# A change to a kernel

A Trainium2 kernel in Tile. Each change is traced through the code before it is run; then its result is given, and at the end why.

## The kernel

This version passes the check below. Parts that the changes do not touch are left out, as marked.

~~~python
import math
from contextlib import ExitStack
import concourse.bass as bass
import concourse.tile as tile
from concourse import mybir
from concourse._compat import with_exitstack
F32 = mybir.dt.float32
BF16 = mybir.dt.bfloat16
U32 = mybir.dt.uint32
I32 = mybir.dt.int32
AF = mybir.ActivationFunctionType
ALU = mybir.AluOpType
AX = mybir.AxisListType
ET = mybir.EngineType
P = 128
# ... lines 16 to 42 stand in the diff
    tc: tile.TileContext,
    x: bass.AP,
    w_lat: bass.AP,
    w_le3: bass.AP,
    expert_w: bass.AP,
    basis: bass.AP,
    golay_t: bass.AP,
    square: bass.AP,
    orders: bass.AP,
    rows: bass.AP,
    out: bass.AP,
):
    nc = tc.nc
    E = x.shape[-1]
    H = E // 2
    NE = expert_w.shape[0]
    L = w_lat.shape[2] - NE
    KC = E // P
    TPT = 4
    BLK = TPT * P
    xf = x.rearrange("b s e -> (b s) e")
    of = out.rearrange("b s e -> (b s) e")
    N = xf.shape[0]
    NT = N // P
    NB = N // BLK
    EPS = 1e-5
# ... lines 69 to 82 stand in the diff
    w_sb = const.tile([P, NE, KC, E], F32, name="w_sb")
    p1 = ExitStack()
    front = p1.enter_context(tc.tile_pool(name="front", bufs=2))
    xin = p1.enter_context(tc.tile_pool(name="xin", bufs=5))
    work = p1.enter_context(tc.tile_pool(name="work", bufs=2))
    sp = p1.enter_context(tc.tile_pool(name="sp", bufs=1))
    small = p1.enter_context(tc.tile_pool(name="small", bufs=3))
    mid = p1.enter_context(tc.tile_pool(name="mid", bufs=1))
    p1c = p1.enter_context(tc.tile_pool(name="p1c", bufs=1))
    cs = p1c.tile([P, X + Q], F32, name="cs")
    cd = p1c.tile([P, X + Q], F32, name="cd")
    cm = p1c.tile([P, 2, X + H], F32, name="cm")
    negb = p1c.tile([P, L], F32, name="negb")
# ... lines 96 to 114 stand in the diff
        nc.sync.dma_start(
            out=xt, in_=xf[b * BLK : (b + 1) * BLK, :].rearrange("(p j) e -> p j e", p=P)
        )
        return xt
    def rsqrt_ops(pool, var, n: int, name: str, to):
# ... lines 120 to 122 left out
        ops = [
            lambda: nc.vector.tensor_scalar(v, var(), EPS, None, ALU.add),
            lambda: nc.vector.tensor_scalar(
                y.bitcast(I32), v.bitcast(I32), -0.5, 1597463007.0, ALU.mult, ALU.add
            ),
        ]
        for i in range(3):
            ops += [
                lambda: nc.vector.tensor_mul(t, y, y),
                lambda: nc.vector.scalar_tensor_tensor(t, t, -0.5, v, ALU.mult, ALU.mult),
# ... lines 133 to 169 left out
    def constants():
        v, g = nc.vector, nc.gpsimd
        ki = sp.tile([P, KC], I32, name="ki")
        g.iota(ki[:, 0:2], pattern=[[2, 2]], base=0, channel_multiplier=4)
        g.iota(ki[:, 2:4], pattern=[[2 * P, 2]], base=1, channel_multiplier=2)
        g.iota(tok, pattern=[[BLK, NB], [1, TPT]], base=0, channel_multiplier=TPT)
        kf = sp.tile([P, KC], F32, name="kf")
        v.tensor_copy(kf, ki)
        kr = sp.tile([P, KC], F32, name="kr")
        v.tensor_scalar(kr, kf, -1.0, float(E), ALU.mult, ALU.add)
        st.ka = sp.tile([P, KC], F32, name="ka")
        v.tensor_tensor(st.ka, kf, kr, ALU.min)
        v.tensor_scalar(st.ka, st.ka, 1.0 / E, 1e-8, ALU.mult, ALU.add)
        st.lx = sp.tile([P, len(scales)], F32, name="lx_sb")
        for i, x_ in enumerate(lx):
# ... lines 185 to 191 stand in the diff
        v.memset(eps, EPS)
        for r in recs:
            v.memset(r, 0.0)
            v.memset(bits_of(r)[:, :, L : L + 1], 1.0)
    def clear_lists():
        nc.gpsimd.memset(zero, 0)
        nl = NPAIR * N // P // 512
        nc.gpsimd.dma_start(
            out=lists.rearrange("(p a n) o -> p a (n o)", p=P, a=nl),
            in_=zero.unsqueeze(1).to_broadcast([P, nl, 512]),
        )
    def setup():
        v = nc.vector
        hst = sp.tile([P, 2, 6], F32, name="hd_st")
        mv = sp.tile([P, 2, 2], F32, name="hd_mv")
        r = sp.tile([P, 2], F32, name="hd_r")
# ... lines 208 to 219 left out
        cnt = sp.tile([P, len(scales)], F32, name="cnt")
# ... lines 221 to 243 left out
        den = n * sum(x_ * x_ for x_ in lx) - sum(lx) ** 2
# ... lines 245 to 263 left out
        ph = sp.tile([P, KC], F32, name="ph")
# ... lines 265 to 277 left out
        for c in range(KC):
            n_ = Q if c < 2 else H
# ... lines 280 to 302 left out
        pw = ps_g.tile([P, 512], F32, name="pg")[:, 0 : KC * L].rearrange(
            "p (c n) -> p c n", n=L
        )
# ... lines 306 to 321 left out
    def setup_code():
        v = nc.vector
        term = sp.tile([96, E], BF16, name="term")
        ops = [
# ... lines 326 to 330 left out
            lambda: v.tensor_scalar(wh[:, 0:H], wl[:, 0:H], 0.5, None, ALU.mult),
# ... lines 332 to 334 left out
        for k in (1, 2):
            ops += [
# ... lines 337 to 342 left out
        ops += [
            lambda: v.tensor_scalar(negb, bel_r, -1.0, None, ALU.mult),
            lambda: v.tensor_copy(ht_b, ht),
            lambda: v.tensor_copy(ident_b, ident),
            lambda: v.tensor_copy(tri_b, tri),
# ... lines 348 to 355 stand in the diff
    NG = NT // GT
    AHEAD_S, AHEAD_L = 11, 17
    PBUFS = AHEAD_S + 1
    PAIRED = NT - 4 * GT
    rounds = [(t, 2 * GT) for t in range(0, PAIRED, 2 * GT)]
    rounds += [(t, GT) for t in range(PAIRED, NT - GT, GT)]
    rounds += [(NT - GT, TPT), (NT - TPT, TPT)]
    xts = {}
    ps_t = p1.enter_context(tc.tile_pool(name="ps_t", bufs=2, space=PSUM))
    ps_g = p1.enter_context(tc.tile_pool(name="ps_g", bufs=2, space=PSUM))
    ps_y = p1.enter_context(tc.tile_pool(name="ps_y", bufs=2, space=PSUM))
    pys = [ps_y.tile([P, 2, 512], F32, name=f"py{i}", bufs=1) for i in range(2)]
# ... lines 368 to 379 stand in the diff
        return rec.bitcast(BF16)[:, :, BITS : BITS + 32]
    groups = [Group() for _ in range(NG)]
    for s in range(NG):
        groups[s].rec = recs[(s // 2) % 3][:, (s % 2) * GT : (s % 2 + 1) * GT, :]
    st = Group()
    ps, pms, pmts, ybs = {}, {}, {}, {}
    def total(g: int):
        k, j = groups[g // GT], g % GT
        if j == 0:
            k.sum = small.tile([P, GT], F32, name="sum")
# ... lines 390 to 392 left out
        ps[g] = front.tile([P, H], F32, name="pp", bufs=PBUFS)
        nc.vector.scalar_tensor_tensor(
            ps[g], xr[:, 0:H], 1.0, xr[:, H:E], ALU.mult, ALU.add,
            accum_out=k.sum[:, j : j + 1],
# ... lines 397 to 406 left out
    def spread(g: int):
        k, j = groups[g // GT], g % GT
        no = small.tile([P, E], BF16, name="no", bufs=2)
        nc.scalar.activation(
            no, xts[g // TPT][:, g % TPT, :], AF.Square, bias=k.sum[:, j : j + 1],
            scale=-float(E), accum_out=k.sq2[:, j : j + 1],
        )
    def scale(s: int):
# ... lines 415 to 442 left out
    def transpose(g: int):
        pm = pms.pop(g)
        pt = ps_t.tile([P, KC, P], F32, name="pt")
        for c in range(KC):
            nc.tensor.transpose(pt[:, c, :], pm[c // 2][:, c % 2 * P : (c % 2 + 1) * P], ident)
        pmts[g] = front.tile([P, KC, P], F32, name="pmt", bufs=2)
        nc.scalar.copy(pmts[g], pt)
# ... lines 450 to 457 left out
        py = pys[g % 2]
# ... lines 459 to 475 left out
    def take_ex(b: int, first: int = 0, past: int = TPT):
# ... lines 477 to 480 left out
        elif a + first == 0:
            k.wide = front.tile([P, 2 * GT, X], F32, name="ex")
# ... lines 483 to 485 left out
    def code(s: int):
# ... lines 487 to 492 left out
        def turn_bits(h):
            if h == 0:
                k.bt = small.tile([L, GT, P], BF16, name="bt", bufs=2)
            pg = ps_g.tile([P, 512], F32, name="pg")[0:L].rearrange("l (j t) -> l j t", t=P)
# ... lines 497 to 501 left out
        def syndrome():
            k.pg = ps_g.tile([P, 512], F32, name="pg")[:, 0 : GT * 12].rearrange(
# ... lines 504 to 535 left out
    def route(n: int):
        t0, S = rounds[n]
        SN = [P, S, NE]
        st = Group()
        def new(name, shape, dt=F32):
            full = [P, {S: 2 * GT}.get(shape[1], shape[1])] + list(shape[2:])
            made = small.tile(full, dt, name=name, bufs=4 if name == "dst" else 1)
            return made[:, 0 : shape[1]]
        def wide(a):
            return a.unsqueeze(2).to_broadcast(SN)
        rv = rev.unsqueeze(1).to_broadcast(SN)
        v = nc.vector
        def begin():
# ... lines 549 to 555 stand in the diff
            v.tensor_tensor(st.pb, st.ex[:, :, L:X], wide(st.mx), ALU.subtract)
            nc.scalar.activation(st.pb, st.pb, AF.Exp)
        def total():
            st.sm = new("sm", [P, S])
            v.tensor_reduce(st.sm, st.pb, AX.X, ALU.add)
        def largest(src, hot):
            def b():
# ... lines 563 to 569 stand in the diff
                v.tensor_tensor(getattr(st, hot), rv, wide(st.at), ALU.is_equal)
            return [b, lambda: v.tensor_mul(st.eq, st.eq, rv), d, e]
        def rest():
            st.pr = new("pr", SN)
            v.scalar_tensor_tensor(
                st.pr, st.hot1, -1e30, st.ex[:, :, L:X], ALU.mult, ALU.add
            )
        def second():
            st.mx = new("m", [P, S])
            v.tensor_reduce(st.mx, st.pr, AX.X, ALU.max)
        final = n + 1 == len(rounds)
        ops = [begin] if final else [begin, shift]
        ops += largest(lambda: st.ex[:, :, L:X], "hot1")
        if final:
            ops += [shift]
        ops += [rest, second] + largest(lambda: st.pr, "hot2")
# ... lines 586 to 604 stand in the diff
        def pair(d, at):
            if d == 1:
                st.oh = new("oh", [P, S, NPAIR], BF16)
            v.tensor_mul(
                st.oh[:, :, at : at + NE - d], st.sel[:, :, 0 : NE - d], st.sel[:, :, d:NE]
            )
        at = 0
        for d in range(1, NE):
            ops.append(lambda d=d, at=at: pair(d, at))
            at += NE - d
        A = S // 4
        def quads():
            st.q4 = small.tile([P, 4, NPAIR], BF16, name="q4", bufs=1)[:, 0:A]
            with nc.allow_low_precision("counts up to 4"):
                v.tensor_reduce(
                    st.q4, st.oh.rearrange("p (a b) k -> p a k b", b=4), AX.X, ALU.add
                )
        def rank():
            pr = ps_g.tile([P, 512], F32, name="pg")[:, 0 : S * NPAIR]
            pr = st.pk = pr.rearrange("p (s k) -> p s k", k=NPAIR)
# ... lines 625 to 652 left out
        def place():
            st.pl = new("pl", [P, S, NPAIR])
            v.tensor_mul(st.pl, st.pk, st.oh)
        def where():
            st.dst = new("dst", [P, S], I32)
            with nc.allow_low_precision("whole numbers"):
                v.tensor_reduce(st.dst, st.pl, AX.X, ALU.add)
        def scatter(j):
            dma = nc.gpsimd.indirect_dma_start(
                out=lists,
                out_offset=bass.IndirectOffsetOnAxis(ap=st.dst[:, j : j + 1], axis=0),
                in_=tok[:, t0 + j : t0 + j + 1],
                in_offset=None,
                bounds_check=NPAIR * N - 1,
                oob_is_err=False,
            )
            tc.declare_no_dep(dma.ins, group="lists", reason="rows of their own")
            tc.add_to_no_dep_group("lists", dma.ins)
# ... lines 671 to 680 stand in the diff
        ranks += [more, lambda: v.tensor_add(cum, cum, st.mo)]
        if final:
            return ops + [None, rank, quads] + ranks + [None] + chances + weights
        ops += [quads, None, rank] + chances + weights
        ops += [lambda: put_records(t0, S)] if t0 + GT < NT else []
        return ops + ranks
    def load_expert(e: int):
# ... lines 688 to 764 stand in the diff
            done = 0
            while routes and done < n:
                op = routes.pop(0)
                if op is None:
                    return
                op()
                done += 1
        def throw(n):
            for _ in range(min(n, len(scatters))):
                scatters.pop(0)()
        def steps(ops, n):
            for _ in range(min(n, len(ops))):
                ops.pop(0)()
# ... lines 778 to 786 stand in the diff
        totals, spreads = list(range(GT, NT)), list(range(GT, NT))
        for g in range(-2, NT):
            if (g + AHEAD_L) % TPT == 0 and 4 <= (g + AHEAD_L) // TPT < NB:
                xts[(g + AHEAD_L) // TPT] = load_block((g + AHEAD_L) // TPT)
            if g == 2:
# ... lines 792 to 796 left out
            if g == NT - 1:
                take_ex(NB - 1, 0, TPT - 1)
            if g + 2 < NT:
                fold(g + 2)
            level()
            steps(scales, 1)
# ... lines 803 to 814 left out
            if g % GT == 1 and g > 1:
                now = code(g // GT - 1)
# ... lines 817 to 821 left out
            if now:
                now.pop(0)()
            if g < PAIRED:
                push(4)
            elif g < NT - TPT:
                push(7)
            else:
                for _ in range(3):
# ... lines 830 to 832 left out
        bits, turn_a, turn_b, syndrome, correct = last
        assert not routes and not scales
        routes += route(len(rounds) - 1)
        push(99)
        push(99)
# ... lines 838 to 875 stand in the diff
            out_offset=None,
            in_=src,
            in_offset=bass.IndirectOffsetOnAxis(ap=idx, axis=0),
# ... lines 879 to 996 stand in the diff
            in_=k.x,
            in_offset=None,
            bounds_check=N - 1,
            oob_is_err=False,
# ... lines 1001 to 1065 stand in the diff
    L0_attn_b_el,
    L0_attn_W_le,
    L0_attn_b_le,
    L0_ffn_router_w,
    L0_ffn_expert_weights,
):
    import numpy as np
    import concourse.bacc as bacc
    from concourse.bass_utils import run_bass_kernel_spmd
    E = L0_attn_x.shape[-1]
    N = L0_attn_x.shape[0] * L0_attn_x.shape[1]
    NE = L0_ffn_expert_weights.shape[0]
    k = np.arange(E)
    turn = 2.0 * np.pi * ((k[:, None] * k[None, :]) % E) / E
    basis = ((np.cos(turn) + np.sin(turn)) / np.sqrt(E)).astype(np.float32)
    basis = np.concatenate([basis[k::n, : E // 2] for k, n in ((0, 4), (2, 4), (1, 2))])
# ... lines 1082 to 1085 left out
    golay_t = np.zeros((24, 12), np.float32)
    golay_t[:12] = [[float(v) for v in r] for r in words]
    golay_t[12:] = np.eye(12)
    square = np.stack([np.eye(P), np.triu(np.ones((P, P)), 1)], axis=1).astype(np.float32)
    w_lat = np.concatenate([np.asarray(L0_attn_W_el), np.asarray(L0_ffn_router_w).T], axis=1)
    w_lat = w_lat.reshape(E // P, P, -1).transpose(1, 0, 2)
# ... lines 1092 to 1116 stand in the diff
        "w_lat": w_lat,
        "w_le3": w_le3.reshape(96, E),
        "expert_w": L0_ffn_expert_weights,
        "basis": basis,
        "golay_t": golay_t,
        "square": square,
        "orders": orders,
        "rows": rows.astype(np.float32),
    }
    arrays = {f"in_{n}": np.ascontiguousarray(a) for n, a in arrays.items()}
    nc = bacc.Bacc("TRN2", target_bir_lowering=False, num_devices=1)
    args = [
        nc.dram_tensor(n, a.shape, mybir.dt.from_np(a.dtype), kind="ExternalInput").ap()
        for n, a in arrays.items()
    ]
    out = nc.dram_tensor("out", L0_attn_x.shape, F32, kind="ExternalOutput").ap()
# ... lines 1133 to 1136 left out
~~~

## The check

Each version is built for the chip and then run in the instruction-level simulator with its race detector on. The run must end, and the outputs must be finite and agree with the reference within bounds. A version can fail by a data race, a semaphore race, a deadlock, NaN or inf, wrong values, a read of memory that it has not written, or a refusal by the build. The simulator fills memory that was never written with NaN and refuses most reads of bytes that still belong to an earlier tile. Tile gives a tile its slot at its first write; tiles of one tag take their slots in the order in which the code first writes them, while other ready work may be reordered; a deadlock over slots is found when the kernel is built. The race detector takes semaphore waits and drains, with what follows from them, as order. Queue order serves between TensorE's matmuls and transposes, except in the row-tile case below; on another engine it does not order a compute instruction's write after an earlier compute instruction's read, whatever the distance. It also counts as data races, when nothing orders them, two engines on one PSUM bank and 32-partition quadrant, reads included; two matmuls from different row tiles of one tiling mode into one bank and quadrant; and two Pool instructions in which different Q7 cores both read or both write the same 16 partitions, the cores being counted from each operand's start partition. A wait on an engine's compute instruction covers its earlier compute instructions. Most reads of SBUF or PSUM bytes last written under another tensor's name are refused, padding included.

## Change 1, to the kernel above

~~~diff
--- before.py
+++ after.py
@@ -16,27 +16,11 @@
 PSUM = bass.MemoryType.PSUM
 DRAM = bass.MemoryType.DRAM
 NPAIR = 28
-RING = 16
 META = 28
 BITS = 24
 IN_RANGE = "worked out on the chip from counts that add up to the number of tokens"
-def pair_path(ne=8):
-    pairs = [(a, b) for a in range(ne) for b in range(a + 1, ne)]
-    path, used = [(0, 1)], {(0, 1)}
-    def go():
-        if len(path) == len(pairs):
-            return True
-        for p in pairs:
-            if p not in used and set(p) & set(path[-1]):
-                path.append(p)
-                used.add(p)
-                if go():
-                    return True
-                path.pop()
-                used.discard(p)
-        return False
-    assert go()
-    return path
+def pairs_of(ne=8):
+    return [(a, a + d) for d in range(1, ne) for a in range(ne - d)]
 @with_exitstack
 def kernel_body(
     ctx: ExitStack,
@@ -69,14 +53,16 @@
     X = L + NE
     Q = E // 4
     WY = X + H
-    NI = 2 * NT + NPAIR - 1
-    NIP = (NI + 3) // 4 * 4
+    NREST = NPAIR - 1
+    NPURE = NT - NREST
+    NITEM = 2 * NREST + NE - 1
     const = ctx.enter_context(tc.tile_pool(name="const", bufs=1))
     bt = ctx.enter_context(tc.tile_pool(name="bt", bufs=1))
     dram = ctx.enter_context(tc.tile_pool(name="dram", bufs=1, space=DRAM))
     lists = dram.tile([NPAIR * N, 1], I32, name="lists")
     recd = dram.tile([N, META], F32, name="recd")
     yd = dram.tile([N, E], F32, name="yd")
+    ed = dram.tile([NITEM * P, E], F32, name="ed")
     ident = const.tile([P, P], F32, name="ident")
     ident_b = const.tile([P, P], BF16, name="ident_b")
     wle3 = const.tile([96, E], BF16, name="wle3")
@@ -96,19 +82,24 @@
     tri = p1c.tile([P, P], F32, name="tri")
     tri_b = p1c.tile([P, P], BF16, name="tri_b")
     ones_b = p1c.tile([P, P], BF16, name="ones_b")
+    ones_f = p1c.tile([1, P], F32, name="ones_f")
     iota_e = p1c.tile([P, NE], F32, name="iota_e")
     cum = p1c.tile([P, NPAIR], BF16, name="cum")
     tok = p1c.tile([P, NT], I32, name="tok")
     eps = p1c.tile([P, 1], F32, name="eps")
-    ord_sb = p1c.tile([NPAIR, 3 * NPAIR], F32, name="ord_sb")
+    NR = 6 * NPAIR + 2 * NPAIR
+    ord_sb = p1c.tile([NPAIR, orders.shape[1]], F32, name="ord_sb")
+    upto_o = ord_sb[:, 0:NPAIR]
+    uptoid_o = ord_sb[:, 0 : 2 * NPAIR]
+    at = 2 * NPAIR
+    len_o = ord_sb[:, at : at + 2 * NE]
+    at += 2 * NE
+    rows_o = ord_sb[:, at : at + 4 * NR].rearrange("p (a n) -> p a n", a=4)
     row_sb = p1c.tile([P, rows.shape[0]], F32, name="row_sb")
     base_r = row_sb[:, 0:NPAIR]
-    dbase_r = row_sb[:, NPAIR : 2 * NPAIR]
-    mem_r = row_sb[:, 2 * NPAIR : (2 + NE) * NPAIR].rearrange("p (e k) -> p e k", e=NE)
-    at = (2 + NE) * NPAIR
-    cnt_r = row_sb[:, at : at + 512]
-    upto_r = row_sb[:, at + 512 : at + 512 + NE * NE].rearrange("p (a b) -> p a b", a=NE)
-    bel_r = row_sb[:, at + 512 + NE * NE :]
+    steplo_r = row_sb[:, NPAIR : 2 * NPAIR]
+    stephi_r = row_sb[:, 2 * NPAIR : 3 * NPAIR]
+    bel_r = row_sb[:, 3 * NPAIR :]
     ht_b = p1c.tile([L, 12], BF16, name="ht_b")
     def load_block(b: int):
         xt = xin.tile([P, TPT, E], F32, name="xt")
@@ -185,7 +176,7 @@
             v.memset(st.lx[:, i : i + 1], x_)
         v.memset(ones_b, 1.0)
         v.memset(cum, 0.0)
-        v.memset(wring, 0.0)
+        v.memset(ones_f, 1.0)
         for e in range(NE):
             v.memset(iota_e[:, e : e + 1], float(e))
         v.tensor_scalar(rev, iota_e, -1.0, float(NE), ALU.mult, ALU.add)
@@ -348,8 +339,6 @@
             lambda: v.tensor_copy(base_b, base_r[0:1, :]),
             lambda: v.tensor_copy(tf, ti),
             lambda: v.tensor_copy(qf, qi),
-            lambda: v.tensor_scalar(vi, vi, 16 * RING - 1, None, ALU.bitwise_and),
-            lambda: v.tensor_scalar(ve, vi, -NONE, None, ALU.add),
         ]
         return ops
     GT = 2 * TPT
@@ -368,12 +357,9 @@
     recs = [p1c.tile([P, 2 * GT, META], F32, name=f"rec{i}") for i in range(3)]
     rev = p1c.tile([P, NE], F32, name="rev")
     base_b = p1c.tile([1, NPAIR], BF16, name="base_b")
-    ti = mid.tile([P, 2], I32, name="ti")
-    tf = mid.tile([P, 2], F32, name="tf")
-    qi = mid.tile([P, NT], I32, name="qi")
-    vi = mid.tile([P, NE], I32, name="vi")
-    ve = mid.tile([P, NE], BF16, name="ve")
-    NONE = 16.0 * ((NT - 1) % RING) + NE
+    ti = mid.tile([P, 1], I32, name="ti")
+    tf = mid.tile([P, 1], F32, name="tf")
+    qi = mid.tile([P, NITEM], I32, name="qi")
     class Group:
         pass
     def bits_of(rec):
@@ -549,7 +535,7 @@
             s, j = t0 // GT, t0 % GT
             st.ex = (groups[s].wide if t0 < PAIRED else groups[s].ex)[:, j : j + S]
             st.rec = recs[(t0 // (2 * GT)) % 3][:, t0 % (2 * GT) : t0 % (2 * GT) + S, :]
-            st.mx = new("mx", [P, S])
+            st.mx = st.m1 = new("mx", [P, S])
             v.tensor_reduce(st.mx, st.ex[:, :, L:X], AX.X, ALU.max)
         def shift():
             st.pb = new("pb", SN)
@@ -563,7 +549,8 @@
                 st.eq = new("eq", SN)
                 v.tensor_tensor(st.eq, src(), wide(st.mx), ALU.is_equal)
             def d():
-                st.at = new("at", [P, S])
+                st.at = new("at" + hot, [P, S])
+                setattr(st, "at" + hot, st.at)
                 v.tensor_reduce(st.at, st.eq, AX.X, ALU.max)
             def e():
                 setattr(st, hot, new(hot, SN))
@@ -586,19 +573,19 @@
         def chosen():
             st.sel = new("sel", SN, BF16)
             v.tensor_add(st.sel, st.hot1, st.hot2)
-        def probs():
-            st.sp = new("sp", SN)
-            v.tensor_mul(st.sp, st.pb, st.sel)
-        def norm_of():
+        def behind():
+            st.p2 = new("p2", [P, S])
+            v.tensor_tensor(st.p2, st.mx, st.m1, ALU.subtract)
+            nc.scalar.activation(st.p2, st.p2, AF.Exp)
+        def den_of():
             st.den = new("den", [P, S])
-            v.tensor_reduce(st.den, st.sp, AX.X, ALU.add)
-        ops += [chosen]
+            v.tensor_add(st.den, st.sm, st.p2)
+        ops += [chosen, behind]
         chances = [
             total,
             lambda: v.reciprocal(st.sm, st.sm),
-            lambda: v.tensor_mul(st.pb, st.pb, wide(st.sm)),
-            probs,
-            norm_of,
+            lambda: v.tensor_mul(st.p2, st.p2, st.sm),
+            den_of,
             lambda: v.tensor_scalar(st.den, st.den, 1e-6, None, ALU.add),
             lambda: v.reciprocal(st.den, st.den),
         ]
@@ -671,10 +658,26 @@
         def more():
             st.mo = small.tile([P, NPAIR], F32, name="mo", bufs=1)
             v.tensor_reduce(st.mo, st.q4.rearrange("p a k -> p k a"), AX.X, ALU.add)
+        def weigh():
+            st.w1 = new("w1", [P, S])
+            v.tensor_mul(st.w1, st.sm, st.den)
+            st.w2 = new("w2", [P, S])
+            v.tensor_mul(st.w2, st.p2, st.den)
+        def biases():
+            v.tensor_mul(st.sm, st.sm, st.w1)
+            v.tensor_mul(st.p2, st.p2, st.w2)
+        def swap():
+            st.lo = new("lo", [P, S])
+            v.tensor_tensor(st.lo, st.athot1, st.athot2, ALU.is_gt)
+            v.tensor_sub(st.den, st.w1, st.w2)
         weights = [
-            lambda: v.tensor_mul(st.rec[:, :, 0:NE], st.sp, wide(st.den)),
-            lambda: v.tensor_mul(st.sp, st.sp, st.rec[:, :, 0:NE]),
-            lambda: v.tensor_reduce(st.rec[:, :, 9], st.sp, AX.X, ALU.add),
+            weigh,
+            biases,
+            lambda: v.tensor_add(st.rec[:, :, 9], st.sm, st.p2),
+            swap,
+            lambda: v.tensor_mul(st.lo, st.lo, st.den),
+            lambda: v.tensor_add(st.rec[:, :, 0], st.w2, st.lo),
+            lambda: v.tensor_sub(st.rec[:, :, 1], st.w1, st.lo),
         ]
         ranks = [None, place, where]
         ranks += [lambda: scatters.extend(lambda j=j: scatter(j) for j in range(S))]
@@ -688,77 +691,126 @@
         nc.sync.dma_start(
             out=w_sb[:, e, :, :], in_=expert_w[e].rearrange("(c p) o -> p c o", p=P)
         )
-    G = 16
-    addrs = {}
-    qf = bt.tile([P, NT], F32, name="qf")
-    begin = bt.tile([P, NPAIR], F32, name="begin")
-    step = bt.tile([P, NPAIR], F32, name="step")
-    woff = bt.tile([1, NIP], I32, name="woff")
-    slot = bt.tile([1, NIP], I32, name="slot")
-    wcol = bt.tile([1, NIP], I32, name="wcol")
-    wring = bt.tile([P, RING * 16], F32, name="wring")
+    qf = bt.tile([P, NITEM], F32, name="qf")
+    toks = bt.tile([P, NPURE], I32, name="toks")
+    woff = bt.tile([1, 2 * P], I32, name="woff")
+    ioff = bt.tile([1, 64], I32, name="ioff")
+    row_r = bt.tile([P, NR], F32, name="row_r")
+    adr_i = bt.tile([P, NITEM], I32, name="adr_i")
+    adr_r = bt.tile([P, 3, NREST], I32, name="adr_r")
     md = Group()
-    def bounds_a():
+    MAGIC = 8388608.0
+    def floors(to, src, shift):
+        nc.vector.tensor_scalar(to, src, shift, 1.0 / P, ALU.add, ALU.mult)
+        nc.vector.tensor_scalar(to, to, MAGIC, -MAGIC, ALU.add, ALU.add)
+    def whole_a():
         pc = ps_g.tile([P, 512], F32, name="pg")[0:NPAIR, 0:P]
         nc.tensor.matmul(pc, cum, ones_b, start=True, stop=True)
+        md.full = mid.tile([NPAIR, P], F32, name="full")
+        floors(md.full, pc, 0.5 - P / 2)
         md.cnt = mid.tile([NPAIR, P], F32, name="cntk")
         nc.vector.tensor_copy(md.cnt, pc)
-    def bounds_b():
-        po = ps_g.tile([P, 512], F32, name="pg")[:, 0 : 3 * NPAIR]
-        nc.tensor.matmul(po, md.cnt, ord_sb, start=True, stop=True)
-        nc.vector.tensor_copy(begin, po[:, 0:NPAIR])
-        md.off = mid.tile([P, 2 * NPAIR], F32, name="off")
-        nc.vector.tensor_copy(md.off, po[:, NPAIR:])
-        nc.vector.tensor_sub(step, dbase_r, md.off[:, NPAIR:])
-    def place_q(t: int, room):
-        cmp = room[:, 0 : G * NPAIR].rearrange("p (g k) -> p g k", k=NPAIR)
-        jump = room[:, G * NPAIR : G * (NPAIR + 1)]
+    def whole_b():
+        po = ps_g.tile([P, 512], F32, name="pg")[:, 0 : 2 * NPAIR]
+        nc.tensor.matmul(po, md.full, uptoid_o, start=True, stop=True)
+        f = mid.tile([P, NPAIR], F32, name="upto_f")
+        nc.vector.tensor_copy(f, po[:, 0:NPAIR])
+        step = mid.tile([P, NPAIR], F32, name="step")
+        nc.vector.tensor_scalar(step, po[:, NPAIR:], -1.0, float(NT), ALU.mult, ALU.add)
+        scr = mid.tile([P, NPAIR], F32, name="scr")
+        at = mid.tile([P, 3], F32, name="at3")
+        for i, st_ in enumerate((step, steplo_r, stephi_r)):
+            nc.vector.scalar_tensor_tensor(
+                scr, f, tf, st_, ALU.is_le, ALU.mult, accum_out=at[:, i : i + 1]
+            )
+        idx = mid.tile([P, 1], I32, name="idx")
+        nc.vector.tensor_add(idx, at[:, 0:1], tf)
+        md.tt = mid.tile([P, P], I32, name="tt")
+        nc.gpsimd.indirect_dma_start(
+            out=md.tt[0:NPURE, :],
+            out_offset=None,
+            in_=lists.rearrange("(r c) o -> r (c o)", c=P),
+            in_offset=bass.IndirectOffsetOnAxis(ap=idx[0:NPURE, :], axis=0),
+            bounds_check=NPAIR * N // P - 1,
+            oob_is_err=False,
+        )
+        pi = ps_g.tile([P, 512], F32, name="pg")[0:1, 0 : 2 * P]
+        for h in range(2):
+            nc.tensor.matmul(
+                pi[:, h * P : (h + 1) * P], at[:, 1 + h : 2 + h], ident, start=True, stop=True
+            )
+        for h in range(2):
+            nc.vector.tensor_scalar(
+                woff[:, h * P : (h + 1) * P], pi[:, h * P : (h + 1) * P], float(h), None, ALU.add
+            )
+    def whole_c():
+        tf_ = mid.tile([P, P], F32, name="ttf")
+        nc.vector.tensor_copy(tf_[0:NPURE, :], md.tt[0:NPURE, :])
+        pt = ps_g.tile([P, 512], F32, name="pg")[:, 0:NPURE]
+        nc.tensor.transpose(pt, tf_[0:NPURE, :], ident[0:NPURE, 0:NPURE])
+        nc.vector.tensor_copy(toks, pt)
+    def rest_a():
+        ph = ps_g.tile([P, 512], F32, name="pg")[0:NPAIR, 0:P]
+        nc.tensor.matmul(ph, upto_o, md.full, start=True, stop=True)
+        md.h = mid.tile([NPAIR, P], F32, name="h")
+        nc.vector.tensor_scalar(md.h, ph, float(NPURE), None, ALU.min)
+    def rest_b():
+        pl = ps_g.tile([P, 512], F32, name="pg")[0:NE, 0:P]
+        nc.tensor.matmul(pl, len_o[:, 0:NE], md.cnt, start=True, stop=False)
+        nc.tensor.matmul(pl, len_o[:, NE:], md.h, start=False, stop=True)
+        md.c = mid.tile([NE, P], F32, name="c")
+        floors(md.c, pl, P / 2 - 0.5)
+    def rest_c():
+        pr = ps_g.tile([P, 512], F32, name="pg")[:, 0:NR]
+        nc.tensor.matmul(pr, md.cnt, rows_o[:, 0, :], start=True, stop=False)
+        nc.tensor.matmul(pr, md.h, rows_o[:, 1, :], start=False, stop=False)
+        nc.tensor.matmul(pr, md.c, rows_o[0:NE, 2, :], start=False, stop=False)
+        nc.tensor.matmul(pr, ones_f, rows_o[0:1, 3, :], start=False, stop=True)
+        nc.vector.tensor_copy(row_r, pr)
+    SEG = NE * (NE - 1)
+    first_r = row_r[:, 0:NPAIR]
+    first_i = row_r[:, 4 * NPAIR : 4 * NPAIR + SEG]
+    step_i = row_r[:, 4 * NPAIR + SEG :]
+    GI = 8
+    def item_adr(j: int, room):
+        n = min(GI, NITEM - j)
+        cmp = room[:, 0 : n * SEG].rearrange("p (g k) -> p g k", k=SEG)
+        jump = room[:, GI * SEG : GI * SEG + n]
         nc.vector.tensor_tensor(
             cmp,
-            qf[:, t : t + G].unsqueeze(2).to_broadcast([P, G, NPAIR]),
-            begin.unsqueeze(1).to_broadcast([P, G, NPAIR]),
+            qf[:, j : j + n].unsqueeze(2).to_broadcast([P, n, SEG]),
+            first_i.unsqueeze(1).to_broadcast([P, n, SEG]),
             ALU.is_ge,
         )
-        nc.vector.tensor_mul(cmp, cmp, step.unsqueeze(1).to_broadcast([P, G, NPAIR]))
+        nc.vector.tensor_mul(cmp, cmp, step_i.unsqueeze(1).to_broadcast([P, n, SEG]))
         nc.vector.tensor_reduce(jump, cmp, AX.X, ALU.add)
-        addrs[t // G] = bt.tile([P, G], I32, name="addr", bufs=2)
-        nc.vector.tensor_add(addrs[t // G], jump, qf[:, t : t + G])
-    def takes_a():
-        end = md.off[:, 0:NPAIR]
-        lo = mid.tile([P, NPAIR], F32, name="lo")
-        nc.vector.tensor_scalar(lo, begin, tf[:, 0:1], None, ALU.max)
-        hi = mid.tile([P, NPAIR], F32, name="hi")
-        nc.vector.tensor_scalar(hi, end, tf[:, 1:2], None, ALU.min)
-        nc.vector.tensor_tensor(lo, lo, hi, ALU.is_lt)
-        use = mid.tile([P, NE, NPAIR], F32, name="use")
-        nc.vector.tensor_mul(use, mem_r, lo.unsqueeze(1).to_broadcast([P, NE, NPAIR]))
-        md.takes = mid.tile([P, NE], F32, name="takes")
-        nc.vector.tensor_reduce(md.takes, use, AX.X, ALU.max)
-        takes_b = mid.tile([P, NE], BF16, name="takes_b")
-        nc.vector.tensor_copy(takes_b, md.takes)
-        md.pn = ps_g.tile([P, 512], F32, name="pg")[:, 0:NE]
-        nc.tensor.matmul(md.pn, tri_b, takes_b, start=True, stop=True)
-    def takes_b():
-        first = mid.tile([P, 1], F32, name="first")
-        nc.vector.tensor_reduce(first, md.pn, AX.X, ALU.add)
-        md.num = mid.tile([P, NE], F32, name="num")
-        run = mid.tile([P, NE, NE], F32, name="run")
-        nc.vector.tensor_mul(
-            run, upto_r, md.takes.unsqueeze(1).to_broadcast([P, NE, NE])
-        )
-        nc.vector.tensor_reduce(md.num, run, AX.X, ALU.add)
-        nc.vector.scalar_tensor_tensor(
-            md.num, md.num, first, md.takes, ALU.add, ALU.mult
-        )
-        md.pi = ps_g.tile([P, 512], F32, name="pg")[0:1, 0:NIP]
-    def takes_c(e: int):
-        hot = mid.tile([P, NIP], BF16, name="hot", bufs=3)
-        nc.vector.tensor_scalar(hot, cnt_r[:, 0:NIP], md.num[:, e : e + 1], None, ALU.is_equal)
-        nc.tensor.matmul(md.pi, ve[:, e : e + 1], hot, start=(e == 0), stop=(e == NE - 1))
-    def takes_d():
-        nc.vector.tensor_scalar(wcol, md.pi, NONE, None, ALU.add)
-        nc.vector.tensor_scalar(woff, wcol, NE - 1, None, ALU.bitwise_and)
-        nc.vector.tensor_scalar(slot, wcol, 4, None, ALU.logical_shift_right)
+        nc.vector.tensor_add(adr_i[:, j : j + n], jump, qf[:, j : j + n])
+    def item_experts(room):
+        cmp = room[0:1, 0 : NITEM * (NE - 1)].rearrange("p (g k) -> p g k", k=NE - 1)
+        starts = first_i.rearrange("p (e k) -> p e k", e=NE)[0:1, 1:, 0]
+        nc.vector.tensor_tensor(
+            cmp,
+            qf[0:1, :].unsqueeze(2).to_broadcast([1, NITEM, NE - 1]),
+            starts.unsqueeze(1).to_broadcast([1, NITEM, NE - 1]),
+            ALU.is_ge,
+        )
+        with nc.allow_low_precision("whole numbers"):
+            nc.vector.tensor_reduce(ioff[:, 0:NITEM], cmp, AX.X, ALU.add)
+    def rest_adr(i: int, room, first, past):
+        n = past - first
+        cmp = room[:, 0 : n * NPAIR].rearrange("p (g k) -> p g k", k=NPAIR)
+        jump = room[:, GI * SEG : GI * SEG + n]
+        q = qf[:, first:past]
+        nc.vector.tensor_tensor(
+            cmp,
+            q.unsqueeze(2).to_broadcast([P, n, NPAIR]),
+            first_r.unsqueeze(1).to_broadcast([P, n, NPAIR]),
+            ALU.is_ge,
+        )
+        step = row_r[:, (1 + i) * NPAIR : (2 + i) * NPAIR]
+        nc.vector.tensor_mul(cmp, cmp, step.unsqueeze(1).to_broadcast([P, n, NPAIR]))
+        nc.vector.tensor_reduce(jump, cmp, AX.X, ALU.add)
+        nc.vector.tensor_add(adr_r[:, i, first:past], jump, q)
     def pass_1():
         now, routes, scales = [], [], []
         def push(n):
@@ -778,9 +830,8 @@
         loads()
         nc.scalar.preload_act_table_set("natural_log_exp_and_others")
         constants()
-        nc.gpsimd.iota(ti, pattern=[[P, 2]], base=0, channel_multiplier=P)
-        nc.gpsimd.iota(vi, pattern=[[1, NE]], base=0, channel_multiplier=16)
-        nc.gpsimd.iota(qi, pattern=[[P, NT]], base=0, channel_multiplier=1)
+        nc.gpsimd.iota(ti, pattern=[[0, 1]], base=0, channel_multiplier=1)
+        nc.gpsimd.iota(qi, pattern=[[P, NITEM]], base=0, channel_multiplier=1)
         setup()
         rest = setup_code()
         scales += scale(0)
@@ -838,38 +889,33 @@
         bits()
         push(99)
         throw(99)
-        bounds_a()
+        whole_a()
         turn_a()
-        bounds_b()
+        whole_b()
         turn_b()
-        place_q(0, mid.tile([P, E], F32, name="cmp"))
         syndrome()
+        rest_a()
         correct()
         push(99)
         put_records(NT - GT, GT)
         assert not routes and not scatters
-        takes_a()
-        takes_b()
-        for e in range(NE):
-            takes_c(e)
-        takes_d()
+        whole_c()
+        rest_b()
+        rest_c()
     with tc.manual_schedule():
         pass_1()
     p1.close()
-    mp = ctx.enter_context(tc.tile_pool(name="mp", bufs=27))
-    xnp = ctx.enter_context(tc.tile_pool(name="xnp", bufs=3))
-    xgp = ctx.enter_context(tc.tile_pool(name="xgp", bufs=22))
-    w2 = ctx.enter_context(tc.tile_pool(name="w2", bufs=2))
-    rings = ctx.enter_context(tc.tile_pool(name="rings", bufs=1))
+    AHEAD_K, AHEAD_X, AHEAD_Y, AHEAD_N, AHEAD_T = 7, 5, 2, 3, 2
+    mp = ctx.enter_context(tc.tile_pool(name="mp", bufs=16))
+    xgp = ctx.enter_context(tc.tile_pool(name="xgp", bufs=12))
+    w2 = ctx.enter_context(tc.tile_pool(name="w2", bufs=3))
     ps_x = ctx.enter_context(tc.tile_pool(name="ps_x", bufs=2, space=PSUM))
     ps_e = ctx.enter_context(tc.tile_pool(name="ps_e", bufs=5, space=PSUM))
     ps_c = ctx.enter_context(tc.tile_pool(name="ps_c", bufs=1, space=PSUM))
-    xring = rings.tile([P, RING, KC * P], F32, name="xring")
-    aring = rings.tile([P, RING, E], F32, name="aring")
-    mix = rings.tile([P, E], F32, name="mix")
+    room = w2.tile([P, GI * SEG + 32], F32, name="room", bufs=1)
     class Tile:
-        pass
-    tiles = {}
+        def __init__(self, kind: str, n: int):
+            self.kind, self.n = kind, n
     def gather(dst, src, idx, limit):
         nc.gpsimd.indirect_dma_start(
             out=dst,
@@ -879,118 +925,129 @@
             bounds_check=limit - 1,
             oob_is_err=False,
         )
-    def fetch_tok(t: int):
-        k = tiles[t] = Tile()
+    def fetch_tok(k):
+        if k.kind == "whole":
+            k.tok = toks[:, k.n : k.n + 1]
+            return
         k.tok = mp.tile([P, 1], I32, name="tok2")
-        at = addrs[t // G][:, t % G : t % G + 1]
-        if t >= AHEAD_R:
-            now = w2.tile([P, 1], I32, name="at", bufs=4)
-            nc.vector.tensor_copy(now, at)
-            at = now
-        gather(k.tok, lists, at, NPAIR * N)
-    def fetch_x(t: int):
-        k = tiles[t]
+        adr = adr_i if k.kind == "item" else adr_r[:, 0, :]
+        gather(k.tok, lists, adr[:, k.n : k.n + 1], NPAIR * N)
+    def fetch_x(k):
         k.x = xgp.tile([P, E], F32, name="xg")
         gather(k.x, xf, k.tok, N)
-        k.rec = mp.tile([P, META], F32, name="rec", bufs=22)
+        k.rec = mp.tile([P, META], F32, name="rec")
         gather(k.rec, recd, k.tok, N)
-    def fetch_y(t: int):
-        k = tiles[t]
-        k.y = w2.tile([P, E], F32, name="yg", bufs=3)
+    def fetch_y(k):
+        if k.kind == "item":
+            return
+        k.y = w2.tile([P, E], F32, name="yg", bufs=4)
         gather(k.y, yd, k.tok, N)
-    def normalize(t: int):
-        k = tiles[t]
-        k.xn = xnp.tile([P, E], F32, name="xn2")
+        if k.kind == "rest":
+            k.parts = []
+            for h in range(2):
+                part = w2.tile([P, E], F32, name=f"part{h}", bufs=2)
+                gather(part, ed, adr_r[:, 1 + h, k.n : k.n + 1], NITEM * P)
+                k.parts.append(part)
+    def normalize(k):
+        if k.kind == "rest":
+            return
+        k.xn = w2.tile([P, E], F32, name="xn2", bufs=3)
         nc.vector.tensor_scalar(
             k.xn, k.x, k.rec[:, 10:11], k.rec[:, 11:12], ALU.subtract, ALU.mult
         )
-    def turn(t: int):
-        k = tiles[t]
-        k.pt = ps_x.tile([P, KC * P], F32, name="pt2")
+    def turn(k):
+        if k.kind == "rest":
+            return
+        pt = ps_x.tile([P, KC * P], F32, name="pt2")
         for c in range(KC):
-            nc.tensor.transpose(
-                k.pt[:, c * P : (c + 1) * P], k.xn[:, c * P : (c + 1) * P], ident
-            )
-    def enter(t: int):
-        nc.scalar.copy(xring[:, t % RING, :], tiles[t].pt)
-    def open_tile(t: int):
-        k = tiles[t]
-        s = t % RING
-        nc.vector.tensor_copy(wring[:, s * 16 : s * 16 + NE], k.rec[:, 0:NE])
-        nc.vector.memset(aring[:, s, :], 0.0)
+            nc.tensor.transpose(pt[:, c * P : (c + 1) * P], k.xn[:, c * P : (c + 1) * P], ident)
+        k.xt = w2.tile([P, KC, P], F32, name="xt2", bufs=4)
+        nc.scalar.copy(k.xt.rearrange("p c t -> p (c t)"), pt)
     regs = {}
-    def load_regs(i: int):
-        for key, src, eng, top in (
-            ("w", woff, ET.PE, NE - 1),
-            ("a", slot, ET.Activation, RING - 1),
-            ("d", slot, ET.DVE, RING - 1),
-            ("c", wcol, ET.DVE, RING * 16 - 1),
-        ):
-            _, vals = nc.values_load_multi_w_load_instructions(
-                src[0:1, i : i + 4],
-                engines=(eng,),
-                min_val=0,
-                max_val=top,
-                skip_runtime_bounds_check_because=IN_RANGE,
-            )
-            for n in range(4):
-                regs[key, i + n] = vals[n]
-    xws = {}
-    def take(i: int):
-        xw = w2.tile([P, KC, P], F32, name="xw", bufs=TAKES + 1)
-        nc.scalar.copy(
-            xw.rearrange("p c t -> p (c t)").unsqueeze(1),
-            xring[:, bass.ds(regs.pop(("a", i)), 1), :],
-        )
-        xws[i] = xw
-    def product(i: int):
-        xw = xws.pop(i)
+    def load_regs(src, i: int):
+        _, vals = nc.values_load_multi_w_load_instructions(
+            src[0:1, i : i + 4],
+            engines=(ET.PE,),
+            min_val=0,
+            max_val=NE - 1,
+            skip_runtime_bounds_check_because=IN_RANGE,
+        )
+        for n in range(4):
+            regs[src is woff, i + n] = vals[n]
+    def expert(k, h: int):
+        src, i = (woff, h * P + k.n) if k.kind == "whole" else (ioff, k.n)
+        if (src is woff, i) not in regs:
+            load_regs(src, i)
+        return regs.pop((src is woff, i))
+    def product(k, h: int):
         pe = ps_e.tile([P, E], F32, name="pe")
-        e = regs.pop(("w", i))
+        e = expert(k, h)
         for c in range(KC):
             nc.tensor.matmul(
                 pe.unsqueeze(1),
-                xw[:, c, :],
+                k.xt[:, c, :],
                 w_sb[:, bass.ds(e, 1), c, :],
                 start=(c == 0),
                 stop=(c == KC - 1),
             )
-        acc = aring[:, bass.ds(regs.pop(("d", i)), 1), :]
-        nc.vector.scalar_tensor_tensor(
-            acc, pe.unsqueeze(1), wring[:, bass.ds(regs.pop(("c", i)), 1)], acc,
-            ALU.mult, ALU.add,
-        )
-    def gate(t: int):
-        acc = aring[:, t % RING, :]
-        nc.scalar.activation(acc, acc, AF.Silu, bias=tiles[t].rec[:, 9:10])
-    def triple(t: int):
-        k = tiles[t]
+        return pe
+    def triple(k):
+        if k.kind == "item":
+            return
         k.b3 = w2.tile([P, 3, 32], BF16, name="b3", bufs=3)
         bits = k.rec.bitcast(BF16)[:, BITS : BITS + 32]
         nc.vector.tensor_copy(k.b3, bits.unsqueeze(1).to_broadcast([P, 3, 32]))
-    def turn_code(t: int):
-        k = tiles[t]
+    def turn_code(k):
+        if k.kind == "item":
+            return
         pc = ps_c.tile([96, P], F32, name="pc")
         nc.tensor.matmul(
             pc, k.b3.rearrange("p k l -> p (k l)"), ident_b, start=True, stop=True
         )
-        k.ct = w2.tile([96, P], BF16, name="ct")
+        k.ct = w2.tile([96, P], BF16, name="ct", bufs=2)
         nc.scalar.copy(k.ct, pc)
-    def mend(t: int):
-        k = tiles[t]
+    def mend(k):
         pw = ps_e.tile([P, E], F32, name="pe")
         nc.tensor.matmul(pw, k.ct, wle3, start=True, stop=True)
         nc.vector.tensor_add(k.y, pw, k.y)
-    def combine(t: int):
-        k = tiles[t]
-        nc.vector.tensor_add(mix[:, 0:Q], k.y[:, 0:Q], k.y[:, Q:H])
-        nc.vector.tensor_sub(mix[:, Q:H], k.y[:, 0:Q], k.y[:, Q:H])
-        nc.vector.tensor_sub(mix[:, H:E], mix[:, 0:H], k.y[:, H:E])
-        nc.vector.tensor_add(mix[:, 0:H], mix[:, 0:H], k.y[:, H:E])
-        nc.vector.tensor_mul(mix, mix, aring[:, t % RING, :])
-        nc.vector.tensor_add(k.x, mix, k.x)
-    def put(t: int):
-        k = tiles.pop(t)
+        k.mix = w2.tile([P, E], F32, name="mix", bufs=2)
+        nc.vector.tensor_add(k.mix[:, 0:Q], k.y[:, 0:Q], k.y[:, Q:H])
+        nc.vector.tensor_sub(k.mix[:, Q:H], k.y[:, 0:Q], k.y[:, Q:H])
+        nc.vector.tensor_sub(k.mix[:, H:E], k.mix[:, 0:H], k.y[:, H:E])
+        nc.vector.tensor_add(k.mix[:, 0:H], k.mix[:, 0:H], k.y[:, H:E])
+    def scaled(out, src, k):
+        nc.scalar.activation(out, src, AF.Copy, scale=k.rec[:, 0:1])
+    def added(k, src):
+        nc.vector.scalar_tensor_tensor(k.acc, src, k.rec[:, 1:2], k.acc, ALU.mult, ALU.add)
+        nc.scalar.activation(k.acc, k.acc, AF.Silu, bias=k.rec[:, 9:10])
+    def work_on(k, beside):
+        if k.kind == "item":
+            pe = product(k, 0)
+            beside()
+            res = w2.tile([P, E], F32, name="res", bufs=3)
+            nc.scalar.copy(res, pe)
+            nc.sync.dma_start(out=ed[k.n * P : (k.n + 1) * P, :], in_=res)
+            return
+        k.acc = w2.tile([P, E], F32, name="acc", bufs=3)
+        if k.kind == "whole":
+            pe = product(k, 0)
+            scaled(k.acc, pe, k)
+            beside()
+            mend(k)
+            added(k, product(k, 1))
+        else:
+            beside()
+            mend(k)
+            scaled(k.acc, k.parts[0], k)
+            added(k, k.parts[1])
+    def combine(k):
+        if k.kind == "item":
+            return
+        nc.vector.tensor_mul(k.mix, k.mix, k.acc)
+        nc.vector.tensor_add(k.x, k.mix, k.x)
+    def put(k):
+        if k.kind == "item":
+            return
         dma = nc.gpsimd.indirect_dma_start(
             out=of,
             out_offset=bass.IndirectOffsetOnAxis(ap=k.tok, axis=0),
@@ -1001,65 +1058,50 @@
         )
         tc.declare_no_dep(dma.ins, group="rows", reason="rows of their own")
         tc.add_to_no_dep_group("rows", dma.ins)
-    LAST = NPAIR // 2
-    AHEAD_R, AHEAD_X, AHEAD_N, AHEAD_T, TAKES = 8, 6, 4, 2, 4
-    CODE = 1
+    LEAD, PAUSE = 12, 6
+    TAIL = 2 * NREST
+    kinds = ["whole"] * LEAD
+    among = NPURE - LEAD - PAUSE - TAIL
+    for j in range(NITEM):
+        kinds += ["item"]
+        kinds += ["whole"] * ((j + 1) * among // NITEM - j * among // NITEM)
+    kinds += ["whole"] * PAUSE + ["rest", "whole", "whole"] * NREST
+    seen = {}
+    tiles = []
+    for kind in kinds:
+        tiles.append(Tile(kind, seen.get(kind, 0)))
+        seen[kind] = tiles[-1].n + 1
+    assert seen == {"whole": NPURE, "item": NITEM, "rest": NREST}
+    half = NREST // 2
+    side = [lambda: item_adr(0, room), lambda: item_experts(room)]
+    side += [lambda j=j: item_adr(j, room) for j in range(GI, NITEM, GI)]
+    side += [
+        lambda i=i, a=a, b=b: rest_adr(i, room, a, b)
+        for i in range(3)
+        for a, b in ((0, half), (half, NREST))
+    ]
+    NTILE = len(tiles)
+    def each(n, op):
+        if 0 <= n < NTILE:
+            op(tiles[n])
     with tc.manual_schedule():
-        for t in range(AHEAD_R):
-            fetch_tok(t)
-            if 1 <= t <= AHEAD_X:
-                fetch_x(t - 1)
-        load_regs(0)
-        for t in range(AHEAD_T):
-            normalize(t)
-            turn(t)
-            enter(t)
-            for i in (0, 1) if t == 0 else range(2, TAKES):
-                take(i)
-            if t == 0:
-                open_tile(0)
-        for t in range(AHEAD_T, AHEAD_N):
-            normalize(t)
-        for i in range(NI + 2 * LAST):
-            t = i // 2
-            f = t - LAST
-            if i % (2 * G) == G // 2 and t // G * G + G < NT:
-                place_q(t // G * G + G, mix)
-            if i % 4 == 0 and i + 4 < NIP:
-                load_regs(i + 4)
-            if i % 2 == 0:
-                if 0 <= f - 1 < NT:
-                    put(f - 1)
-                if t + AHEAD_R < NT:
-                    fetch_tok(t + AHEAD_R)
-                if t + AHEAD_X < NT:
-                    fetch_x(t + AHEAD_X)
-                if 0 <= f + 2 < NT:
-                    fetch_y(f + 2)
-                if t + AHEAD_N < NT:
-                    normalize(t + AHEAD_N)
-                if 0 < t and t + AHEAD_T < NT:
-                    turn(t + AHEAD_T)
-            elif t + 1 < NT:
-                open_tile(t + 1)
-            if i % 2 == 0 and 0 < t and t + AHEAD_T < NT:
-                enter(t + AHEAD_T)
-            if 0 < i and i + TAKES < NI:
-                take(i + TAKES)
-            if i < NI:
-                product(i)
-            if i == 0:
-                turn(AHEAD_T)
-                enter(AHEAD_T)
-                take(TAKES)
-            if i % 2 == 0 and 0 <= f + CODE < NT:
-                turn_code(f + CODE)
-            if i % 2 == 1 and 0 <= f + CODE + 2 < NT:
-                triple(f + CODE + 2)
-            if i % 2 == 1 and 0 <= f < NT:
-                mend(f)
-                gate(f)
-                combine(f)
+        for n in range(-AHEAD_K, NTILE + 2):
+            each(n + AHEAD_K, fetch_tok)
+            each(n + AHEAD_X, fetch_x)
+            each(n + AHEAD_Y, fetch_y)
+            each(n - 1, combine)
+            each(n - 1, put)
+            each(n + AHEAD_N, normalize)
+            each(n + 2, triple)
+            def beside():
+                each(n + AHEAD_T, turn)
+                each(n + 1, turn_code)
+            if 0 <= n < NTILE:
+                work_on(tiles[n], beside)
+            else:
+                beside()
+            if n >= 0 and side:
+                side.pop(0)()
 def kernel(
     L0_attn_x,
     L0_attn_W_el,
@@ -1092,25 +1134,46 @@
     w_le3 = np.zeros((3, 32, E), np.float32)
     w_le3[:, :24] = np.asarray(L0_attn_W_le)
     w_le3[:, 24] = np.asarray(L0_attn_b_le)
-    pairs = [(a, a + d) for d in range(1, NE) for a in range(NE - d)]
-    path = pair_path(NE)
-    rank = [path.index(p) for p in pairs]
-    before = np.array([[float(rj < rk) for rk in rank] for rj in rank])
-    upto = np.array([[float(rj <= rk) for rk in rank] for rj in rank])
-    prev = np.array([[float(rj == rk - 1) for rk in rank] for rj in rank])
-    orders = np.concatenate([before, upto, prev], axis=1).astype(np.float32)
+    pairs = pairs_of(NE)
+    dims = 2 * NPAIR + NE + 1
+    unit = np.eye(dims)
+    n_, h_, c_, one = unit[:NPAIR], unit[NPAIR : 2 * NPAIR], unit[2 * NPAIR : -1], unit[-1]
+    whole = [h_[k] - (h_[k - 1] if k else 0.0) for k in range(NPAIR)]
+    left = [n_[k] - P * whole[k] for k in range(NPAIR)]
+    row_at = [k * float(N) * one + P * whole[k] for k in range(NPAIR)]
+    first = [sum(left[:k], 0.0 * one) for k in range(NPAIR)]
+    segs = [
+        [pairs.index(tuple(sorted((e, (e + i) % NE)))) for i in range(1, NE)] for e in range(NE)
+    ]
+    starts = [
+        P * sum(c_[:e], 0.0 * one) + sum([left[k] for k in segs[e][:i]], 0.0 * one)
+        for e in range(NE)
+        for i in range(NE - 1)
+    ]
+    flat = [k for s in segs for k in s]
+    def of_pair(k, e):
+        return starts[e * (NE - 1) + segs[e].index(k)]
+    def steps(a):
+        return [a[i] - (a[i - 1] if i else 0.0) for i in range(len(a))]
+    cols = list(first)
+    cols += steps([row_at[k] - first[k] for k in range(NPAIR)])
+    cols += steps([of_pair(k, pairs[k][0]) - first[k] for k in range(NPAIR)])
+    cols += steps([of_pair(k, pairs[k][1]) - first[k] for k in range(NPAIR)])
+    cols += starts
+    cols += steps([row_at[k] - s for k, s in zip(flat, starts)])
+    cols = np.stack(cols, axis=1)
+    lens = np.stack([sum(left[k] for k in segs[e]) for e in range(NE)], axis=1)
+    upto = np.triu(np.ones((NPAIR, NPAIR)))
+    tall = np.zeros((4, NPAIR, cols.shape[1]))
+    tall[0], tall[1] = cols[:NPAIR], cols[NPAIR : 2 * NPAIR]
+    tall[2, :NE], tall[3, 0] = cols[2 * NPAIR : -1], cols[-1]
+    orders = np.concatenate(
+        [upto, np.eye(NPAIR), lens[:NPAIR], lens[NPAIR : 2 * NPAIR], *tall], axis=1
+    ).astype(np.float32)
     base = np.arange(NPAIR) * float(N)
-    dbase = base - np.array([base[rank.index(r - 1)] if r else 0.0 for r in rank])
-    mem = np.array([[float(e in p) for p in pairs] for e in range(NE)])
+    ends = np.array(pairs + [pairs[-1]], dtype=np.float64)
     rows = np.concatenate(
-        [
-            base,
-            dbase,
-            mem.reshape(-1),
-            1.0 + np.arange(512),
-            np.tril(np.ones((NE, NE))).reshape(-1),
-            np.asarray(L0_attn_b_el),
-        ]
+        [base, *(ends[1:] - ends[:-1]).T, np.asarray(L0_attn_b_el)]
     )
     arrays = {
         "x": L0_attn_x,
~~~

### Trace

1. The diff, hunk by hunk.
 - Helpers: `pair_path` and `RING` go, `pairs_of` comes. `NREST`, `NPURE`, `NITEM` and DRAM `ed` are new.
 - p1c: `ones_f`, a wider `ord_sb`, a narrower `row_sb`. The `wring` memset is replaced by one of `ones_f`.
 - mid: `ti`/`tf` become [P,1], `qi` [P,NITEM]; `vi`/`ve` go.
 - route: `athot1`/`athot2`, `m1`, `p2`, `w1`, `w2`, `lo`; record columns 0 and 1 replace eight weights.
 - Planning: `whole_*`, `rest_*`, `item_adr`, `item_experts`, `rest_adr`, on tag `pg` and new bt tiles.
 - Phase 2: the rings go. Three tile kinds, new pools, loads to PE registers only.
 - Host: `orders` and `rows` rebuilt.

2. Sizes. `ki[:, 2:4]` gives KC=4, E=512, H=256. NT is not printed. The old `ti` held the two boundaries of one tile per partition, so NT<=128. The assert needs `among = NT-27-72` not negative, so NT>=99. With NT=128: NPURE=101, NITEM=61, among=29.

3. Host shapes. `cols` has 28*4+56+56=224 columns, equal to `NR`. `orders` is 28+28+8+8+896=968 wide, and the `at` offsets 56 and 72 match. `rows` is three 28s plus the bias, matching slices 0, 28, 56, 84.

4. Space. Phase 2: `w_sb` 65536, xgp 24576, mp 16*(32+128)=2560, w2 about 50112 bytes, far under 208 KiB. In phase 1 `ord_sb` grows about 3.5 KiB while `row_sb` loses 3.0 KiB, and bt and mid shrink by more. PSUM: 2+5+1=8 banks. Closed.

5. Router arithmetic. `st.m1` keeps tile `mx`, while `second` writes tag `m`, so `behind` subtracts two distinct tiles. p1=1/sum, p2=exp(l2-l1)*p1, den=1/(p1+p2+1e-6): the old weights. `at` is NE minus the expert, so `is_gt` marks the first choice as the lower one. Then `w2+lo` goes to column 0 and `w1-lo` to column 1. In the final round `shift` precedes `second`, so it still reads the first maximum. The single `athot` slots are read by `swap` before the next queued route writes them.

6. Is four more ops per round too many for `assert not routes and not scales`? A paired round has about 44 known entries against 16 calls of `push(4)`. The last rounds' pushes stand in lines left out, so this cannot be counted fully.

7. `floors(md.full, pc, 0.5 - P/2)`: for x=128q+r the value is q+(r-63.5)/128, rounding to q when q>=1. Does q=0 work? Below 2^23 the fp32 spacing is 0.5, so r=0 gives -0.5. A pair with fewer than 32 tokens would therefore break. The mean is 16384/28=585 tokens, so this needs strongly skewed routing, which the printed inputs do not suggest. The ceiling form adds +63.5, stays nonnegative and is right.

8. Whole tiles. `upto` is triu, so po gives cumulative H_k. idx = t + sum over H_k<=t of (NT-full_k) = k*NT + t-H_{k-1}, the right row of 128 list entries. The remainders sum to at most 27*128, so at least 101 whole tiles exist. The expert steps start from pair (0,1), and `float(h)` adds the missing 1. `tt[0:101]` is gathered, cast and transposed with `ident[0:101,0:101]`, and only those rows are read. The gather follows `throw(99)` and is not in the `lists` no-dep group.

9. PSUM groups. The two `pi` matmuls both start in one bank at disjoint columns. The Trainium skill's PSUM page says `first_mm` clears bits and not data; neither group accumulates later, so both stay right. `rest_c` accumulates K=28, 28, 8, 1, all from partition 0, hence one row tile. Between `syndrome` and `correct` only `ph` takes a `pg` slot; two slots suffice.

10. Items. Leftovers total 27*128, doubled 54*128. Eight ceilings add at most 7, giving 61 items. Starts never decrease. A gap runs past a pair's count into entries cleared to 0 by `clear_lists`, so token 0 is a valid gather. The rest addresses use `of_pair` starts in `ed`, below 61*128. Integers stay under 2^24.

11. Room: 8*56=448 plus jump; experts 61*7=427; rest 14*28=392. All fit in 480.

12. Schedule. `item_adr(0)` runs at n=0, `item_experts` at n=1, the remaining item addresses at n=2..8, the rest addresses at n=9..14. Item 0 is at position 12, its token fetched at n=5. Item 8 is at 23, fetched at 16. Item 60 is at 100; the first rest tile is at 108, and its `ed` gather at n=106. Every `ed` row has been written by then, and DRAM tile `ed` is in no no-dep group.

13. xg lives about seven trips of 12, tok2 nine of 16, yg n..n+2 of 4. xn2 needs 2 of 3, xt2 3 of 4, b3 2 of 3. `ct` for n+1 is made in `beside` before `mend(n)` reads its own: 2 of 2. `part` is refetched every three trips with 2 slots, and its readers come earlier in the code. `mix(n-1)` is combined before `mend(n)`. No cycle.

14. Register loads. woff reads 100..103 and 228..231, all written, since both halves write 128 entries. For `ioff`, `load_regs(ioff, 60)` reads `src[0:1, 60:64]`, while `tensor_reduce(ioff[:, 0:NITEM], ...)` writes only 0..60. Are 61..63 unwritten? Yes; no printed line fills them. `ioff` has its own bt slot, so no earlier tile owns the bytes. They enter as int32 patterns into registers that no `product` pops, and the runtime bounds check is skipped. NaN filling harms only what uses the value. Whether the simulator refuses such an integer load is not shown.

15. Operands. ACT `Copy` from PSUM or SBUF with a [P,1] fp32 scale is a normal activation. `added` reads PSUM for whole tiles and SBUF for rest tiles; both start at partition 0. Pool touches no PSUM. `mend` and `product` take separate `pe` tiles, so no bank is shared while two engines use it.

16. Weighing. No certain fault was found. The riskiest access is the tail of `ioff`, read but unused; the line that limits it is `regs.pop((src is woff, i))`, with i never above 60. Next come a pair with under 32 tokens and the hidden push counts. The forecast is a pass, with the unwritten tail the main doubt.

Verdict before the run: it passes the check (chance of passing: 64 in 100).

### Result

The version read memory that it had not written, or went out of bounds.

~~~text
RuntimeError: Attempt to read data for sbuf tensor ioff_131 (id: 38) accessed memory that's partially uninitialized
~~~

## Trying a fix

Step 14 found this fault: `ioff_131` is `ioff`, partially uninitialized where the load from 60 takes 60..63, since NITEM is 61. The repair must write 61..63 before any load; `item_experts`, beside the reduce, fills the row in one place and keeps the four-wide load.

~~~diff
--- before.py
+++ after.py
@@ -797,4 +797,5 @@
         with nc.allow_low_precision("whole numbers"):
             nc.vector.tensor_reduce(ioff[:, 0:NITEM], cmp, AX.X, ALU.add)
+        nc.vector.memset(ioff[:, NITEM:], 0)
     def rest_adr(i: int, room, first, past):
         n = past - first
~~~

The reduce writes 0..60 and the memset 61..63, so all 64 entries hold valid experts before the first load at position 12. The columns are disjoint, no space is added, and the load waits for both writes. `woff` needs nothing, as its 256 entries are written. What remains is a fault hidden behind the stop, such as a pair with fewer than 32 tokens or a late `ed` gather; neither looks likely. Chance of passing: 84 in 100.

The patched version passed the check.

The pass confirms that the unwritten tail of `ioff` was the obstacle and that nothing else stops the check on these inputs; the patched version was not run on a chip. The memset only quiets the check: all popped values stay the same. It gives up no part of the change. `MAGIC` is another place to mend, since `floors(md.full, ...)` gives -0.5 for a pair with at most 31 tokens; the token counts per pair are not printed, so no run shown is known to test that case.

## Why change 1 failed

The deciding rule, from the check, is that a register load that reads never-written SBUF memory fails, whatever becomes of the value. Before the change `NIP = (NI + 3) // 4 * 4` sized the loaded rows, and the writes of `wcol`, `woff` and `slot` filled them whole, so each group of four was written. By the code, stale bytes in the new tail would reach only three unused PE registers, so only the checker objects.

The trace in hindsight. Step 14 found the exact access, then assumed that only use of the value matters, with "NaN filling harms only what uses the value" and a doubt whether an integer load is refused. Step 16 turned that into a pass through `regs.pop((src is woff, i))`. The check as printed lists "a read of memory that it has not written" as a failure by itself, without a condition on dtype or later use, and the four-wide slice is a read. The popped key limits use of registers, not the bytes loaded.

The comparison with `woff` was sound: both halves write all 128 entries, so 100 to 103 and 228 to 231 are defined.

Step 7's small-count weakness in `floors` holds arithmetically for a pair with at most 31 tokens, but it does not produce this message. The patched version keeps `MAGIC = 8388608.0` and passes, so on these inputs the weakness does not make the check fail. It remains for strongly skewed routing.

To carry over. When a change loads registers in fixed groups from a newly filled tile, compare the end of the last group with the end of the written range. Under this check an unwritten entry fails at the load, even if its register is never used.
